# Self-attention, cross-attention, GEGLU, second cross-attention and feed-forward blocks

A Trainium2 kernel in raw Bass, and a series of changes to it. Each change is traced through the code, then its result is given.

The kernel runs five phases, SELF, CROSS, GEGLU, CROSS2 and FFN, each over eight groups of two 128-row tiles, and prepares the next one or two groups while the current one runs. The tensor engine fills rotating PSUM `stage` banks and counts each fill in `full`; the scalar and vector engines empty them and count their copies in `act` and `dve`, while GpSimd does the softmax multiplies, biases, masks and split remainders. `Counts` plays the whole schedule in Python and records the semaphore value that each step must wait for. `wait_stage` lets entry n of `cnt.uses` start only after the copies of entry n - 3, except that the first three entries of a group rely on the waits at the head of `group` and on one `dve` wait at the third entry. A prologue folds the weights for SELF and CROSS and fills the first group's eight key banks before `each_group` starts.

## The inputs

The reference program's inputs, by name, type and shape:

~~~text
x: float32 [32, 64, 128]
ctx_768: float32 [32, 64, 96]
L0_xattn_Wq1: float32 [128, 1024]
L0_xattn_Wk1: float32 [128, 1024]
L0_xattn_Wv1: float32 [128, 1024]
L0_xattn_Wo1: float32 [1024, 128]
L0_xattn_bo1: float32 [128]
L0_xattn_Wq2: float32 [128, 1024]
L0_xattn_Wk2: float32 [96, 1024]
L0_xattn_Wv2: float32 [96, 1024]
L0_xattn_Wo2: float32 [1024, 128]
L0_xattn_bo2: float32 [128]
L0_xattn_Wp: float32 [128, 1024]
L0_xattn_bp: float32 [1024]
L0_xattn_Wf: float32 [512, 128]
L0_xattn_bf: float32 [128]
L0_xattn_g1: float32 [128]
L0_xattn_b1: float32 [128]
L0_xattn_g2: float32 [128]
L0_xattn_b2: float32 [128]
L0_xattn_g3: float32 [128]
L0_xattn_b3: float32 [128]
L1_xattn_Wq: float32 [128, 128]
L1_xattn_bq: float32 [128]
L1_xattn_Wk: float32 [96, 128]
L1_xattn_bk: float32 [128]
L1_xattn_Wv: float32 [96, 128]
L1_xattn_bv: float32 [128]
L1_xattn_Wo: float32 [128, 128]
L1_xattn_bo: float32 [128]
L1_xattn_ln_g: float32 [128]
L1_xattn_ln_b: float32 [128]
L1_xattn_W1: float32 [128, 512]
L1_xattn_b1: float32 [512]
L1_xattn_W2: float32 [512, 128]
L1_xattn_b2: float32 [128]
~~~

## The kernel

This version passes the check below. Parts that the changes do not touch are left out, as marked.

~~~python
import concourse.bass as bass
from concourse import mybir
from contextlib import ExitStack
F32 = mybir.dt.float32
F32R = mybir.dt.float32r
ACT = mybir.ActivationFunctionType
ALU = mybir.AluOpType
AX = mybir.AxisListType
B, N, D, C = 32, 64, 128, 96
H, DH = 16, 64
H1 = D // H
FF = 4 * D
EPS = 1e-5
ROWS = 128
TILES = B * N // ROWS
T = 2
GB = T * ROWS // N
GR = T * ROWS
GROUPS = TILES // T
PAIRS = H // 2
BANK = 512
SELF, CROSS, GEGLU, CROSS2, FFN = range(5)
PHASES = 5
WITH_CTX = (CROSS, CROSS2)
K_BY_DVE = (3, 4)
Z_BY_ACT = (0, 1, 2)
def copiers(kind, i):
    if kind in ("fa", "fb"):
        return 1, 1
    if kind == "wt":
        return (1, 0) if i % 2 == 0 else (0, 1)
    if kind == "k":
        return (0, 1) if i in K_BY_DVE else (1, 0)
    if kind == "z":
        return (2, 0) if i in Z_BY_ACT else (1, 1)
    if kind in ("x", "qk", "at", "up1"):
        return 1, 0
    return 0, 1
class Step:
    def __init__(self, phase, first, turn=None, turns=1):
        self.phase, self.first, self.turn, self.turns = phase, first, turn, turns
        self.parity = first % 2
    def ahead(self, k):
        if self.first + k < GROUPS:
            return Step(self.phase, self.first + k, self.turn, self.turns)
        assert self.turn is None
        return Step(self.phase + 1, self.first + k - GROUPS) if self.phase + 1 < PHASES else None
    def before(self):
        return Step(self.phase, self.first - 1, self.turn, self.turns) if self.first > 0 else None
    def at(self, scale, offset=0):
        if self.turn is None:
            return self.first * scale + offset
        return self.turn * (2 * scale) + (self.first * scale + offset)
class Counts:
    def __init__(self):
# ... lines 56 to 61 left out
        for p in range(PHASES):
            for g in range(GROUPS):
                self.group(p, g)
    def tick(self, name, key, n=1):
        self.total[name] = self.total.get(name, 0) + n
        self.value[(name, *key)] = self.total[name]
    def use(self, kind, p, g, i=0):
        self.tick("full", (kind, p, g, i))
        for name, n in zip(("act", "dve"), copiers("up1" if kind == "up" and p == FFN else kind, i)):
            self.tick(name, (kind, p, g, i), n)
        self.uses.append((kind, p, g, i))
    def fold(self, p):
        for kind, n in (("wt", 6), ("fa", 4), ("fb", 4)):
            for i in range(n):
                self.use(kind, p, 0, i)
    def x(self, p, g):
        if p != CROSS2:
            for name in ("stats", "mean", "rstd", "biased"):
                self.tick(name, (p, g))
            if p == FFN:
                self.tick("summed2", (p, g))
        self.tick("normed", (p, g))
        if p != CROSS2:
            self.tick("high", (p, g))
            self.tick("rest", (p, g))
        if p in WITH_CTX:
            self.tick(f"ctx{g % 2}", (p, g), 16)
            self.tick("ctx_turned", (p, g))
        self.use("x", p, g)
    def p(self, p, g):
        for kind, n in {SELF: [("k", 8)], CROSS: [("k", 8)], CROSS2: [("qk", 1), ("v", 1)]}.get(p, [("up", 4)]):
            for i in range(n):
                self.use(kind, p, g, i)
                if kind == "up" and p == GEGLU:
                    self.tick("gelu", (p, g, i))
        if p == CROSS2:
            for t in range(T):
                self.tick("masked", (p, g, t))
    def group(self, p, g):
        self.start[("act", p, g)] = self.total["act"]
        self.start[("dve", p, g)] = self.total["dve"]
        self.start[("uses", p, g)] = len(self.uses)
        one, two = Step(p, g).ahead(1), Step(p, g).ahead(2)
        if p in (SELF, CROSS):
            for t in range(T):
                self.softmax(p, g, t)
            if one.phase != GEGLU:
                self.p(one.phase, one.first)
            for t in range(T):
                for i in range(4):
                    self.use("z", p, g, 4 * t + i)
                self.turned(p, g, t)
                if t == 0:
                    self.tick("out0", (p, g))
            if one.phase == GEGLU:
                self.p(one.phase, one.first)
            self.x(two.phase, two.first)
            self.use("out1", p, g)
        elif p == CROSS2:
            if one.phase == CROSS2:
                self.p(one.phase, one.first)
            self.softmax(p, g, 1)
            if g > 0:
                self.finish(p, g - 1)
            self.turned(p, g, 0)
            if one.phase == CROSS2:
                self.x(two.phase, two.first)
            self.tick("out0", (p, g))
            self.turned(p, g, 1)
            if one.phase == CROSS2:
                self.softmax(one.phase, one.first, 0)
            self.use("out1", p, g)
            for t in range(T):
                self.tick("norm", (p, g, t))
            if one.phase != CROSS2:
                self.x(two.phase, two.first)
                self.p(one.phase, one.first)
                self.finish(p, g)
        else:
            if one:
                self.p(one.phase, one.first)
            if two:
                self.x(two.phase, two.first)
            self.use("down", p, g)
            if one and one.phase == CROSS2:
                self.softmax(one.phase, one.first, 0)
    def softmax(self, p, g, t):
        for name in ("scores", "max", "shifted", "exp"):
            self.tick(name, (p, g, t))
        if p != CROSS2:
            for name in ("sums", "recip", "probs"):
                self.tick(name, (p, g, t))
    def turned(self, p, g, t):
        for c in range(2):
            self.tick("turned", (p, g, t, c))
        self.tick("pt_act", (p, g, t))
        if p != CROSS2:
            self.tick("pt_dve", (p, g, t))
# ... lines 160 to 170 left out
    def at(self, name, step, *rest, kind=None):
        head = (name,) if kind is None else (name, kind)
        tail = rest if kind is None else (rest or (0,))
        return self.linear(lambda g: self.value[(*head, step.phase, g, *tail)], step)
# ... lines 175 to 178 left out
def attention_blocks(nc, w, out):
    cnt = Counts()
    ctx = ExitStack()
    with ctx:
        def sb(name, shape, dt=F32):
            return ctx.enter_context(nc.sbuf_tensor(name, shape, dt))
        def ps(name, shape):
            return ctx.enter_context(nc.psum_tensor(name, shape, F32))
        def sem(name):
            return ctx.enter_context(nc.semaphore(name))
# ... lines 189 to 235 left out
        BIAS = 100
        FIRST_VECTORS = {G1: "L0_xattn_g1", B1_: "L0_xattn_b1", BIAS + BO1: "L0_xattn_bo1"}
        VECTORS = {G2: "L0_xattn_g2", B2_: "L0_xattn_b2", G3: "L0_xattn_g3", B3_: "L0_xattn_b3", G4: "L1_xattn_ln_g",
# ... lines 239 to 288 left out
        def each_group(eng, body, tail_ffn=2):
            for p in range(PHASES):
                lead, tail = (2 if p == CROSS2 else 0), (tail_ffn if p == FFN else 2)
                for g in range(lead):
                    body(Step(p, g))
                turns = (GROUPS - tail - lead) // 2
                with eng.Fori(0, turns) as turn:
                    body(Step(p, lead, turn, turns))
                    body(Step(p, lead + 1, turn, turns))
                for g in range(GROUPS - tail, GROUPS):
                    body(Step(p, g))
        def halves(ap):
            return ap.rearrange("p (h n) -> p h n", n=N)
# ... lines 302 to 322 left out
        def _(sp):
# ... lines 324 to 366 left out
            def store(step):
                sp.wait_ge(dve, cnt.at("dve", step, kind="down"))
                sp.dma_start(o[:, bass.ds(step.at(T), T), :],
                             row_slice(rows2, step, 0, T).rearrange("p (t d) -> p t d", d=D)).then_inc(stored, 16)
# ... lines 371 to 377 left out
        def _(pe):
# ... lines 379 to 381 left out
            def wait_stage(n, group):
                if group is not None:
                    into = n - cnt.start[("uses", group.phase, group.first)]
                    if into == 2:
                        pe.wait_ge(dve, cnt.start_of("dve", group))
                    if into < 3:
                        return
                elif n < 3:
                    return
                kind, p, g, i = cnt.uses[n - 3]
                turn, turns = (group.turn, group.turns) if group is not None else (None, 1)
                a, v = copiers("up1" if kind == "up" and p == FFN else kind, i)
                if a:
                    pe.wait_ge(act, cnt.at("act", Step(p, g, turn, turns), i, kind=kind))
                if v:
                    pe.wait_ge(dve, cnt.at("dve", Step(p, g, turn, turns), i, kind=kind))
            def three(dst, weights, moving, start=True):
                (wh, wr), (mh, mr) = weights, moving
# ... lines 400 to 402 left out
            def fold(p):
                s0 = Step(p, 0)
                for m, key in enumerate("kqv"):
                    k = C if p == CROSS and key != "q" else D
                    pe.wait_ge(loaded_w[p][key], 16)
                    for c in range(2):
                        n, bank = stage_for("wt", s0, 2 * m + c)
                        wait_stage(n, None)
                        for q in range(4):
                            last = nc.tensor.transpose(bank[:, q * 128:q * 128 + k],
                                                       raw[p][key][0:k, (4 * c + q) * 128:(4 * c + q + 1) * 128],
                                                       ident[0:k, 0:k])
                        last.then_inc(full, 1)
                pe.wait_ge(act, cnt.at("act", s0, 4, kind="wt"))
                pe.wait_ge(dve, cnt.at("dve", s0, 5, kind="wt"))
                k = kdim[p]
                for i in range(4):
                    c, e = divmod(i, 2)
                    n, bank = stage_for("fa", s0, i)
                    wait_stage(n, None)
                    for q in range(4):
                        last = nc.tensor.matmul(bank[0:k, q * D:(q + 1) * D],
                                                turned_w["k"][64 * e:64 * e + 64, 4 * c + q, 0:k],
                                                turned_w["q"][64 * e:64 * e + 64, 4 * c + q, :], start=True, stop=True)
                    last.then_inc(full, 1)
                pe.wait_ge(loaded_w[p]["o"], 16)
                for i in range(4):
                    c, e = divmod(i, 2)
                    n, bank = stage_for("fb", s0, i)
                    wait_stage(n, None)
                    for q in range(4):
                        last = nc.tensor.matmul(bank[0:k, q * D:(q + 1) * D],
                                                turned_w["v"][64 * e:64 * e + 64, 4 * c + q, 0:k],
                                                raw[p]["o"][64 * e:64 * e + 64, (4 * c + q) * D:(4 * c + q + 1) * D],
                                                start=True, stop=True)
                    last.then_inc(full, 1)
            def x_step(s, group):
                n, bank = stage_for("x", s)
                wait_stage(n, group)
                pe.wait_ge(normed, cnt.at("normed", s))
                if s.phase in WITH_CTX:
                    pe.wait_ge(ctx_loaded[s.parity], cnt.at(f"ctx{s.parity}", s))
                    for t in range(T):
                        last = nc.tensor.transpose(bank[0:C, GR + t * ROWS:GR + (t + 1) * ROWS],
# ... lines 447 to 450 left out
                last.then_inc(full, 1)
            def p_step(s, group):
                par = s.parity
                if s.phase != CROSS2:
                    pe.wait_ge(rest, cnt.at("rest", s))
                if s.phase in (SELF, CROSS):
                    k = kdim[s.phase]
                    if s.phase == SELF and group is None:
                        pe.wait_ge(act, cnt.at("act", Step(SELF, 0), 3, kind="fb"))
                        pe.wait_ge(dve, cnt.at("dve", Step(SELF, 0), 3, kind="fb"))
                    for i in range(8):
                        n, bank = stage_for("k", s, i)
                        wait_stage(n, group)
                        for e in range(2):
                            last = three(bank[:, e * GR:(e + 1) * GR],
                                         [m[0:k, 2 * i + e, :] for m in fold_a[s.phase]],
                                         [m[0:k, :] for m in src[par]])
                        last.then_inc(full, 1)
                elif s.phase == CROSS2:
                    n, bank = stage_for("qk", s)
                    wait_stage(n, group)
                    nc.tensor.matmul(bank[:, 0:GR], wq1[:, :], xT[par][:, :], start=True, stop=True)
                    nc.tensor.matmul(bank[:, GR:2 * GR], wk1[:, :], cT[par][:, :], start=True, stop=True)\
                        .then_inc(full, 1)
                    n, bank = stage_for("v", s)
                    wait_stage(n, group)
                    for t in range(T):
                        last = nc.tensor.matmul(bank[:, t * D:(t + 1) * D], cT[par][:, t * ROWS:(t + 1) * ROWS],
                                                wv1[:, :], start=True, stop=True)
                    last.then_inc(full, 1)
                else:
                    if s.turn is None and s.first == 0:
                        pe.wait_ge(rest_w, 1 if s.phase == GEGLU else 2)
                    for i in range(4):
                        n, bank = stage_for("up", s, i)
                        wait_stage(n, group)
                        if s.phase == GEGLU:
                            three(bank[:, 0:GR], [m[:, i * 128:(i + 1) * 128] for m in wp_s], [m[:, :] for m in src[par]])
                            last = three(bank[:, GR:2 * GR], [m[:, FF + i * 128:FF + (i + 1) * 128] for m in wp_s],
                                         [m[:, :] for m in src[par]])
                        else:
                            last = three(bank[:, 0:GR], [m[:, i * 128:(i + 1) * 128] for m in w1_s],
                                         [m[:, :] for m in src[par]])
                        last.then_inc(full, 1)
            def scores_step(s, t):
                if s.phase == CROSS2:
                    pe.wait_ge(masked, cnt.at("masked", s, t))
                stat = (qT if s.phase == CROSS2 else xT)[s.parity]
                for c in range(2):
# ... lines 500 to 504 left out
            def z_step(s, banks):
                k = kdim[s.phase]
                for i in banks:
                    t, e, c = i // 4, i // 2 % 2, i % 2
                    n, bank = stage_for("z", s, i)
                    wait_stage(n, s)
                    last = three(bank[:, :], [m[0:k, t * ROWS:(t + 1) * ROWS] for m in src[s.parity]],
                                 [m[0:k, e, 4 * c:4 * c + 4, :] for m in fold_b[s.phase]])
                    last.then_inc(full, 1)
            def turn_step(s, t):
                if s.phase == CROSS2:
                    pe.wait_ge(exped, cnt.at("exp", s, t))
                else:
                    pe.wait_ge(probs, cnt.at("probs", s, t))
                for c in range(2):
                    for q in range(4):
                        a = 4 * c + q
                        last = nc.tensor.transpose(scp[:, 2 * t + c, q * 128:(q + 1) * 128],
                                                   pr[t][:, a * 128:(a + 1) * 128], ident[:, :])
                    last.then_inc(turned, 1)
            def out_step(s, t):
                if t == 0:
                    bank, done = out0p, out0
                else:
                    n, bank = stage_for("out1", s)
                    wait_stage(n, s)
                    done = full
                pe.wait_ge(pt_act, cnt.at("pt_act", s, t))
                if s.phase != CROSS2:
                    pe.wait_ge(pt_dve, cnt.at("pt_dve", s, t))
                for a in range(PAIRS):
                    if s.phase != CROSS2 and a % 4 == 0:
                        i = 4 * t + 2 + a // 4
                        pe.wait_ge(act, cnt.at("act", s, i, kind="z"))
                        pe.wait_ge(dve, cnt.at("dve", s, i, kind="z"))
                    for b in range(2):
                        if s.phase == CROSS2:
                            v = 2 * (H1 + 1)
                            last = nc.tensor.matmul(bank[64 * b:64 * b + 64, a * v:(a + 1) * v],
                                                    pt[t][:, a, 64 * b:64 * b + 64],
                                                    vb[s.parity][:, 2 * t + b, a, :], start=True, stop=True)
                        else:
                            last = nc.tensor.matmul(bank[64 * b:64 * b + 64, 0:D], pt[t][:, a, 64 * b:64 * b + 64],
                                                    zt[:, 2 * t + b, a, :], start=(a == 0), stop=(a == PAIRS - 1))
                last.then_inc(done, 1)
            def at_step(s, group):
                n, bank = stage_for("at", s)
                wait_stage(n, group)
                pe.wait_ge(dve, cnt.at("dve", s, kind="out1"))
                for t in range(T):
                    last = nc.tensor.transpose(bank[:, t * ROWS:(t + 1) * ROWS], att[:, t, :], ident[:, :])
                last.then_inc(full, 1)
            def wo_step(s, group):
                n, bank = stage_for("wo", s)
                wait_stage(n, group)
                pe.wait_ge(act, cnt.at("act", s, kind="at"))
                for t in range(T):
                    last = nc.tensor.matmul(bank[:, t * D:(t + 1) * D], attT[:, t * ROWS:(t + 1) * ROWS],
                                            wo1[:, :], start=True, stop=True)
                last.then_inc(full, 1)
            def group(s):
                one, two = s.ahead(1), s.ahead(2)
                pe.wait_ge(act, cnt.start_of("act", s))
                pe.wait_ge(dve, cnt.start_of("dve", s) - 1)
                if s.phase in (SELF, CROSS):
                    scores_step(s, 0)
# ... lines 571 to 584 left out
                elif s.phase == CROSS2:
# ... lines 586 to 601 left out
                    if last:
                        x_step(two, s)
                        p_step(one, s)
                        at_step(s, s)
                        wo_step(s, s)
                else:
                    if one:
                        p_step(one, s)
                    if two:
                        x_step(two, s)
                    n, bank = stage_for("down", s)
                    wait_stage(n, s)
                    wd = wf if s.phase == GEGLU else w2
                    for t in range(T):
                        for i in range(FF // 128):
                            last = nc.tensor.matmul(bank[:, t * D:(t + 1) * D],
                                                    hid[s.parity][:, i, t * ROWS:(t + 1) * ROWS], wd[:, i, :],
                                                    start=(i == 0), stop=(i == FF // 128 - 1))
                    last.then_inc(full, 1)
                    if one and one.phase == CROSS2:
                        scores_step(one, 0)
            pe.wait_ge(made_ident, 2)
            fold(SELF)
            x_step(Step(SELF, 0), None)
            x_step(Step(SELF, 1), None)
            fold(CROSS)
            p_step(Step(SELF, 0), None)
            pe.wait_ge(loaded_ffn, 16 * 8)
            each_group(pe, group)
        @block.scalar
        def _(sc):
            def copy(dst, s):
                return nc.scalar.activation(dst, s, ACT.Copy)
            def fold(p):
                s0, k = Step(p, 0), kdim[p]
                for m, key in enumerate("kqv"):
                    kk = k if key != "q" else D
                    sc.wait_ge(full, cnt.at("full", s0, 2 * m, kind="wt"))
                    bank = stage[cnt.bank("wt", s0, 2 * m)]
                    copy(turned_w[key][:, 0:4, 0:kk],
                         bank[:, :].rearrange("p (q k) -> p q k", q=4)[:, :, 0:kk]).then_inc(act, 1)
                for kind, dst in (("fa", fold_a[p]), ("fb", fold_b[p])):
                    for i in range(4):
                        c, e = divmod(i, 2)
                        sc.wait_ge(full, cnt.at("full", s0, i, kind=kind))
                        bank = stage[cnt.bank(kind, s0, i)]
                        copy(parts(kind, dst[0], c, e, k),
                             bank[0:k, :].rearrange("p (q d) -> p q d", q=4)).then_inc(act, 1)
            def x_step(s):
                sc.wait_ge(full, cnt.at("full", s, kind="x"))
# ... lines 652 to 665 left out
                copy(src[s.parity][0][0:k, :], (cT if s.phase == CROSS else xT)[s.parity][:, :]).then_inc(high, 1)
            def p_step(s, which=None):
                par = s.parity
                if s.phase in (SELF, CROSS):
                    for i in which:
                        if i in K_BY_DVE:
                            continue
                        sc.wait_ge(full, cnt.at("full", s, i, kind="k"))
                        copy(*key_copy(s, i)).then_inc(act, 1)
                elif s.phase == CROSS2:
                    sc.wait_ge(full, cnt.at("full", s, kind="qk"))
                    bank = stage[cnt.bank("qk", s)]
                    nc.scalar.activation(qT[par][:, :], bank[:, 0:GR], ACT.Identity, bias=cols[:, BQ:BQ + 1])
                    nc.scalar.activation(kT[par][:, :], bank[:, GR:2 * GR], ACT.Identity,
                                         bias=cols[:, BK:BK + 1]).then_inc(act, 1)
                else:
                    for i in range(4):
                        sc.wait_ge(full, cnt.at("full", s, i, kind="up"))
                        bank = stage[cnt.bank("up", s, i)]
                        if s.phase == GEGLU:
                            if i >= 2:
                                sc.wait_ge(dve, cnt.at("dve", s, i - 2, kind="up"))
                            nc.scalar.activation(ge[i % 2][:, :], bank[:, GR:2 * GR], ACT.Gelu,
                                                 bias=cols[:, BP + 4 + i:BP + 5 + i]).then_inc(gelued, 1)
                        else:
                            nc.scalar.activation(hid[par][:, i, :], bank[:, 0:GR], ACT.Gelu,
                                                 bias=cols[:, BF1 + i:BF1 + i + 1]).then_inc(act, 1)
            def exp_step(s, t):
                sc.wait_ge(shifted, cnt.at("shifted", s, t))
                nc.scalar.activation(pr[t][:, :], pr[t][:, :], ACT.Exp, scale=scale[s.phase]).then_inc(exped, 1)
            def pt_step(s, t):
                banks = 2 if s.phase == CROSS2 else 1
                for c in range(banks):
                    sc.wait_ge(turned, cnt.at("turned", s, t, c))
                    last = copy(pt[t][:, 4 * c:4 * c + 4, :],
                                scp[:, 2 * t + c, :].rearrange("p (q n) -> p q n", q=4))
                last.then_inc(pt_act, 1)
            def z_step(s, banks):
                for i in banks:
                    sc.wait_ge(full, cnt.at("full", s, i, kind="z"))
                    for b in range(2 if i in Z_BY_ACT else 1):
                        copy(*value_copy(s, i, b)).then_inc(act, 1)
            def at_step(s):
                sc.wait_ge(full, cnt.at("full", s, kind="at"))
                copy(attT[:, :], stage[cnt.bank("at", s)][:, 0:GR]).then_inc(act, 1)
            def group(s):
                one, two = s.ahead(1), s.ahead(2)
                if s.phase in (SELF, CROSS):
                    exp_step(s, 0)
                    if one.phase == GEGLU:
                        z_step(s, (0,))
                        exp_step(s, 1)
                        z_step(s, (1, 2))
                    else:
                        p_step(one, range(3))
                        exp_step(s, 1)
                        p_step(one, range(3, 8))
                        z_step(s, (0, 1, 2))
                    pt_step(s, 0)
                    z_step(s, (3, 4, 5, 6))
                    pt_step(s, 1)
                    z_step(s, (7,))
                    if one.phase == GEGLU:
                        p_step(one)
                    x_step(two)
                elif s.phase == CROSS2:
                    before, last = s.before(), one.phase != CROSS2
                    if not last:
                        p_step(one)
                    exp_step(s, 0)
                    if before:
                        at_step(before)
                    pt_step(s, 0)
                    if not last:
                        x_step(two)
                    exp_step(s, 1)
                    pt_step(s, 1)
                    if last:
                        x_step(two)
                        p_step(one)
                        at_step(s)
                else:
                    if one:
                        p_step(one)
                    if two:
                        x_step(two)
# ... lines 752 to 765 left out
        def _(ve):
            def fold_turn(p):
                s0, k = Step(p, 0), kdim[p]
                for m, key in enumerate("kqv"):
# ... lines 770 to 772 left out
                    nc.vector.tensor_copy(turned_w[key][:, 4:8, 0:kk],
                                          bank[:, :].rearrange("p (q k) -> p q k", q=4)[:, :, 0:kk]).then_inc(dve, 1)
            def fold_rest(p, kind, dst):
                s0, k = Step(p, 0), kdim[p]
                for i in range(4):
# ... lines 778 to 780 left out
                    nc.vector.tensor_tensor(parts(kind, dst[1], c, e, k),
                                            bank[0:k, :].rearrange("p (q d) -> p q d", q=4),
                                            parts(kind, dst[0].bitcast(F32), c, e, k), ALU.subtract).then_inc(dve, 1)
            def stats_step(s):
                buf = rows2 if s.phase == FFN else rows
                for t in range(T):
                    last = nc.vector.bn_stats(stats[s.parity][:, t, :], row_slice(buf, s, t))
                last.then_inc(stated, 1)
                ve.wait_ge(stated, cnt.at("stats", s))
                nc.vector.tensor_copy(seen[:, :], stats[s.parity][:, T - 1, 0:1])
                for t in range(T):
                    last = nc.vector.bn_aggr(mv[s.parity][:, t, :], stats[s.parity][:, t, :])
                last.then_inc(meaned, 1)
                ve.wait_ge(meaned, cnt.at("mean", s))
                nc.vector.tensor_scalar(veps[s.parity][:, :], mv[s.parity][:, :, 1], EPS, None, ALU.add)\
                    .then_inc(epsed, 1)
            def norm_step(s):
                if s.phase == CROSS2:
                    nc.vector.tensor_copy(xn[:, :, :], row_slice(rows, s, 0, T).rearrange("p (t d) -> p t d", t=T))\
                        .then_inc(normed, 1)
                    return
                ve.wait_ge(rooted, cnt.at("rstd", s))
                buf = rows2 if s.phase == FFN else rows
                for t in range(T):
                    last = nc.vector.tensor_scalar(xn[:, t, :], row_slice(buf, s, t), mv[s.parity][:, t, 0:1],
                                                   rstd[s.parity][:, t:t + 1], ALU.subtract, ALU.mult)
                last.then_inc(normed, 1)
            def p_step(s, which=range(4)):
                par = s.parity
                if s.phase in (SELF, CROSS):
                    for i in K_BY_DVE:
                        ve.wait_ge(full, cnt.at("full", s, i, kind="k"))
                        nc.vector.tensor_copy(*key_copy(s, i)).then_inc(dve, 1)
                elif s.phase == CROSS2 and which[0] == 0:
                    ve.wait_ge(full, cnt.at("full", s, kind="v"))
                    bank = stage[cnt.bank("v", s)]
                    for t in range(T):
                        for b in range(2):
                            for e in range(2):
                                h = slice(64 * b, 64 * b + 64)
                                v = bank[h, t * D:(t + 1) * D].rearrange("p (a e d) -> p a e d", e=2, d=H1)[:, :, e, :]
                                vv = bias[h, BV, :].rearrange("p (a e d) -> p a e d", e=2, d=H1)[:, :, e, :]
                                last = nc.vector.tensor_tensor(
                                    vb[par][64 * e:64 * e + 64, 2 * t + b, :, e * (H1 + 1):e * (H1 + 1) + H1],
                                    v, vv, ALU.add)
                    last.then_inc(dve, 1)
                elif s.phase == GEGLU:
                    for i in which:
                        ve.wait_ge(gelued, cnt.at("gelu", s, i))
                        bank = stage[cnt.bank("up", s, i)]
                        nc.vector.scalar_tensor_tensor(hid[par][:, i, :], bank[:, 0:GR], cols[:, BP + i:BP + i + 1],
                                                       ge[i % 2][:, :], op0=ALU.add, op1=ALU.mult).then_inc(dve, 1)
            def max_step(s, t):
                ve.wait_ge(scores, cnt.at("scores", s, t))
                sc3 = scp[:, 2 * t:2 * t + 2, :].rearrange("p c (h n) -> p (c h) n", n=N)
                nc.vector.tensor_reduce(mx[:, t, :], sc3, AX.X, ALU.max).then_inc(maxed, 1)
                ve.wait_ge(maxed, cnt.at("max", s, t))
                nc.vector.tensor_tensor(halves(pr[t][:, :]), sc3, mx[:, t, :, None].to_broadcast([ROWS, H, N]),
                                        ALU.subtract).then_inc(shifted, 1)
            def sum_step(s, t):
                ve.wait_ge(exped, cnt.at("exp", s, t))
                nc.vector.tensor_reduce(sm[:, t, :], halves(pr[t][:, :]), AX.X, ALU.add).then_inc(summed, 1)
                ve.wait_ge(summed, cnt.at("sums", s, t))
                nc.vector.reciprocal(rc[:, t, :], sm[:, t, :]).then_inc(recip, 1)
            def z_step(s, banks):
                for i in banks:
                    if i not in Z_BY_ACT:
                        ve.wait_ge(full, cnt.at("full", s, i, kind="z"))
                        nc.vector.tensor_copy(*value_copy(s, i, 1)).then_inc(dve, 1)
            def pt_step(s, t):
                ve.wait_ge(turned, cnt.at("turned", s, t, 1))
                nc.vector.tensor_copy(pt[t][:, 4:8, :],
                                      scp[:, 2 * t + 1, :].rearrange("p (q n) -> p q n", q=4)).then_inc(pt_dve, 1)
            def out_step(s, t):
                if t == 0:
                    ve.wait_ge(out0, cnt.at("out0", s))
                    bank = out0p
                else:
                    ve.wait_ge(full, cnt.at("full", s, kind="out1"))
                    bank = stage[cnt.bank("out1", s)]
                if s.phase == CROSS2:
# ... lines 862 to 864 left out
                    last = nc.vector.tensor_tensor(att[:, t, :].rearrange("p (h v) -> p h v", v=H1), o[:, :, 0:H1],
                                                   rc[:, t, :, None].to_broadcast([ROWS, H, H1]), ALU.mult)
                    if t == 1:
                        last.then_inc(dve, 1)
                else:
                    r = row_slice(rows, s, t)
                    last = nc.vector.tensor_tensor(r, bank[:, 0:D], r, ALU.add)
                    if t == 1:
                        last.then_inc(dve, 1)
            def wo_step(s):
                ve.wait_ge(full, cnt.at("full", s, kind="wo"))
                bank = stage[cnt.bank("wo", s)]
                nc.vector.tensor_tensor(row_slice(rows2, s, 0, T).rearrange("p (t d) -> p t d", t=T),
                                        bank[:, 0:GR].rearrange("p (t d) -> p t d", t=T),
                                        bias[:, None, BO3, :].to_broadcast([ROWS, T, D]), ALU.add).then_inc(dve, 1)
            def group(s):
                one, two = s.ahead(1), s.ahead(2)
                if s.phase in (SELF, CROSS):
                    stats_step(two)
                    max_step(s, 0)
                    max_step(s, 1)
                    if one.phase != GEGLU:
                        p_step(one)
                    sum_step(s, 0)
                    norm_step(two)
                    sum_step(s, 1)
                    z_step(s, (0, 1, 2))
                    pt_step(s, 0)
                    z_step(s, (3, 4))
                    out_step(s, 0)
                    z_step(s, (5, 6))
                    pt_step(s, 1)
                    z_step(s, (7,))
                    if one.phase == GEGLU:
                        p_step(one)
                    out_step(s, 1)
                elif s.phase == CROSS2:
                    before, last = s.before(), one.phase != CROSS2
                    max_step(s, 0)
                    if before:
                        out_step(before, 1)
                    if last:
                        max_step(s, 1)
                    if two.phase == FFN:
                        stats_step(two)
                    norm_step(two)
                    if not last:
                        p_step(one)
                        max_step(s, 1)
                    if before:
# ... lines 915 to 920 left out
                else:
                    if s.phase == GEGLU:
                        if two.phase != CROSS2:
                            stats_step(two)
                        p_step(one, (0, 1))
                        norm_step(two)
                        p_step(one, (2, 3))
# ... lines 928 to 937 left out
                    r = row_slice(rows if s.phase == GEGLU else rows2, s, 0, T)
                    nc.vector.tensor_tensor(r, bank[:, 0:GR], r, ALU.add).then_inc(dve, 1)
            fold_turn(SELF)
            ve.wait_ge(loaded_rows[0], 16)
# ... lines 942 to 956 left out
        def _(gp):
# ... lines 958 to 976 left out
            def rstd_step(s):
                gp.wait_ge(epsed, cnt.at("rstd", s))
                nc.gpsimd.tensor_tensor(rstd[s.parity][:, :], veps[s.parity][:, :], neghalf[:, :], ALU.pow)\
                    .then_inc(rooted, 1)
            def bias_step(s):
                if s.phase == CROSS2:
                    return
                gp.wait_ge(normed, cnt.at("normed", s))
                buf = rows2 if s.phase == FFN else rows
                r = row_slice(buf, s, 0, T)
                r3 = r.rearrange("p (t d) -> p t d", t=T)
                b = {SELF: BO1, CROSS: BO2, GEGLU: BFF, FFN: BLAST}[s.phase]
                nc.gpsimd.tensor_tensor(r3, r3, bias[:, None, b, :].to_broadcast([ROWS, T, D]), ALU.add)\
                    .then_inc(biased, 1)
                if s.phase == FFN:
                    gp.wait_ge(biased, cnt.at("biased", s))
                    nc.gpsimd.tensor_tensor(r, r, row_slice(rows, s, 0, T), ALU.add).then_inc(summed2, 1)
            def rest_step(s):
                if s.phase == CROSS2:
                    return
                k = C if s.phase == CROSS else D
                gp.wait_ge(high, cnt.at("high", s))
                hp, rp = src[s.parity]
                nc.gpsimd.tensor_tensor(rp[0:k, :], (cT if s.phase == CROSS else xT)[s.parity][:, :],
                                        hp.bitcast(F32)[0:k, :], ALU.subtract).then_inc(rest, 1)
            def mask_step(s, group):
                gp.wait_ge(act, cnt.at("act", s, kind="qk"))
                for t in range(T):
                    if group.phase == CROSS2:
                        gp.wait_ge(scores, cnt.at("scores", group, t))
                    for b in (2 * t, 2 * t + 1):
                        last = nc.gpsimd.tensor_tensor(kt[:, b, :, :],
                                                       kT[s.parity][:, None, b * N:(b + 1) * N].to_broadcast([D, H, N]),
                                                       headmask[:, :, None].to_broadcast([D, H, N]), ALU.mult)
                    last.then_inc(masked, 1)
            def group(s):
                one, two = s.ahead(1), s.ahead(2)
                if s.phase != FFN and two.phase != CROSS2:
                    rstd_step(two)
                if s.phase in (SELF, CROSS):
                    bias_step(two)
                    for t in range(T):
                        gp.wait_ge(recip, cnt.at("recip", s, t))
                        nc.gpsimd.tensor_tensor(halves(pr[t][:, :]), halves(pr[t][:, :]),
                                                rc[:, t, :, None].to_broadcast([ROWS, H, N]), ALU.mult).then_inc(probs, 1)
                    rest_step(two)
                else:
                    if one and one.phase == CROSS2:
                        mask_step(one, s)
                    if one is None or one.phase == FFN:
                        three = s.ahead(3)
                        if three:
                            rstd_step(three)
                    if two:
                        rest_step(two)
                        bias_step(two)
            gp.wait_ge(loaded_first, 16 * len(FIRST_VECTORS))
            gp.wait_ge(made_half, 1)
            gp.wait_ge(made_mask, 3)
            gp.wait_ge(made_vb, 6)
            for g in range(2):
                rstd_step(Step(SELF, g))
            for g in range(2):
                bias_step(Step(SELF, g))
                rest_step(Step(SELF, g))
            for n, (whole, s) in enumerate(((wp, wp_s), (w1, w1_s))):
                gp.wait_ge(high_w, n + 1)
# ... lines 1044 to 1046 left out
_OUTS = [((B, N, D), "float32")]
def kernel(**inputs):
# ... lines 1049 to 1054 left out
    for name, value in inputs.items():
        a = _np.ascontiguousarray(value)
        arrays[f"in_{name}_dram"] = a
        aps[name] = nc.dram_tensor(f"in_{name}_dram", a.shape, _mybir.dt.from_np(a.dtype), kind="ExternalInput").ap()
    outs = [nc.dram_tensor(f"out_{i}_dram", shape, _mybir.dt.from_np(_np.dtype(dtype)), kind="ExternalOutput").ap()
# ... lines 1060 to 1064 left out
~~~

## The check

Each version is built for the chip and then run in the instruction-level simulator with its race detector on. The run must end, and the outputs must be finite and agree with the reference within bounds. A version can fail by a data race (a PSUM bank conflict among them), a semaphore race, a deadlock, NaN or inf, wrong values, a read of memory that it has not written, or a refusal by the build. The simulator fills memory that was never written with NaN and refuses most reads of bytes that still belong to an earlier tile.

## Change 1, to the kernel above

~~~diff
--- before.py
+++ after.py
@@ -530,9 +530,9 @@
                     wait_stage(n, s)
                     done = full
                 pe.wait_ge(pt_act, cnt.at("pt_act", s, t))
-                if s.phase != CROSS2:
-                    pe.wait_ge(pt_dve, cnt.at("pt_dve", s, t))
                 for a in range(PAIRS):
+                    if s.phase != CROSS2 and a == 4:
+                        pe.wait_ge(pt_dve, cnt.at("pt_dve", s, t))
                     if s.phase != CROSS2 and a % 4 == 0:
                         i = 4 * t + 2 + a // 4
                         pe.wait_ge(act, cnt.at("act", s, i, kind="z"))
@@ -627,6 +627,7 @@
             fold(CROSS)
             p_step(Step(SELF, 0), None)
             pe.wait_ge(loaded_ffn, 16 * 8)
+            pe.wait_ge(dve, cnt.start[("dve", SELF, 0)])
             each_group(pe, group)
         @block.scalar
         def _(sc):
@@ -711,15 +712,17 @@
             def group(s):
                 one, two = s.ahead(1), s.ahead(2)
                 if s.phase in (SELF, CROSS):
-                    exp_step(s, 0)
                     if one.phase == GEGLU:
+                        exp_step(s, 0)
                         z_step(s, (0,))
                         exp_step(s, 1)
                         z_step(s, (1, 2))
                     else:
-                        p_step(one, range(3))
+                        p_step(one, range(2))
+                        exp_step(s, 0)
+                        p_step(one, range(2, 5))
                         exp_step(s, 1)
-                        p_step(one, range(3, 8))
+                        p_step(one, range(5, 8))
                         z_step(s, (0, 1, 2))
                     pt_step(s, 0)
                     z_step(s, (3, 4, 5, 6))
@@ -883,11 +886,11 @@
                     stats_step(two)
                     max_step(s, 0)
                     max_step(s, 1)
+                    sum_step(s, 0)
                     if one.phase != GEGLU:
                         p_step(one)
-                    sum_step(s, 0)
+                    sum_step(s, 1)
                     norm_step(two)
-                    sum_step(s, 1)
                     z_step(s, (0, 1, 2))
                     pt_step(s, 0)
                     z_step(s, (3, 4))
@@ -1014,11 +1017,11 @@
                 if s.phase != FFN and two.phase != CROSS2:
                     rstd_step(two)
                 if s.phase in (SELF, CROSS):
-                    bias_step(two)
                     for t in range(T):
                         gp.wait_ge(recip, cnt.at("recip", s, t))
                         nc.gpsimd.tensor_tensor(halves(pr[t][:, :]), halves(pr[t][:, :]),
                                                 rc[:, t, :, None].to_broadcast([ROWS, H, N]), ALU.mult).then_inc(probs, 1)
+                    bias_step(two)
                     rest_step(two)
                 else:
                     if one and one.phase == CROSS2:
~~~

The change waits for `pt_dve` at `a == 4` in `out_step`, adds a `dve` wait before `each_group(pe, group)`, and reorders the scalar, vector and GpSimd work of SELF and CROSS groups. Two things are to be checked: whether the matmuls with `a < 4` read only the part of `pt[t]` that `pt_act` covers, and whether the reordered `exp_step`, `sum_step`, `p_step` and `bias_step` waits form no cycle.

Outside CROSS2, scalar `pt_step` copies one bank, `pt[t][:, 4 * c:4 * c + 4, :]` with `c` = 0, and increments `pt_act`; the vector engine copies `pt[t][:, 4:8, :]` and increments `pt_dve`. `out_step` indexes `pt[t]` by `a`. Pairs 0 to 3 follow the `pt_act` wait and pairs 4 to 7 the wait at `a == 4`, so every matmul reads a copied row.

The new `dve` wait asks for 24: 11 increments per fold, twice, plus keys 3 and 4. Key 7's `wait_stage` in the initial `p_step` already asked for key 4, count 24. Inside a group, keys 0 and 1 need no stage wait, and `exp_step(s, 0)` then needs only `shifted` from `max_step`. Vector keys 3 and 4 need scalar copies 0 and 1, made before that exponential. Key 2 precedes `exp_step(s, 1)`; keys 6 and 7 need vector copies 3 and 4, made before `sum_step(s, 1)`. `probs` needs `recip`, while `bias_step(two)` needs `normed`, set after both sums. No circle closes.

Verdict: it passes the check.

Result: the version passed the check.

## Change 2, to the kernel above

~~~diff
--- before.py
+++ after.py
@@ -22,7 +22,7 @@
 SELF, CROSS, GEGLU, CROSS2, FFN = range(5)
 PHASES = 5
 WITH_CTX = (CROSS, CROSS2)
-K_BY_DVE = (3, 4)
+K_BY_DVE = (4, 6)
 Z_BY_ACT = (0, 1, 2)
 def copiers(kind, i):
     if kind in ("fa", "fb"):
@@ -627,6 +627,7 @@
             fold(CROSS)
             p_step(Step(SELF, 0), None)
             pe.wait_ge(loaded_ffn, 16 * 8)
+            pe.wait_ge(dve, cnt.start[("dve", SELF, 0)])
             each_group(pe, group)
         @block.scalar
         def _(sc):
@@ -717,9 +718,9 @@
                         exp_step(s, 1)
                         z_step(s, (1, 2))
                     else:
-                        p_step(one, range(3))
+                        p_step(one, range(4))
                         exp_step(s, 1)
-                        p_step(one, range(3, 8))
+                        p_step(one, range(4, 8))
                         z_step(s, (0, 1, 2))
                     pt_step(s, 0)
                     z_step(s, (3, 4, 5, 6))
@@ -883,11 +884,11 @@
                     stats_step(two)
                     max_step(s, 0)
                     max_step(s, 1)
+                    sum_step(s, 0)
                     if one.phase != GEGLU:
                         p_step(one)
-                    sum_step(s, 0)
+                    sum_step(s, 1)
                     norm_step(two)
-                    sum_step(s, 1)
                     z_step(s, (0, 1, 2))
                     pt_step(s, 0)
                     z_step(s, (3, 4))
@@ -1014,11 +1015,11 @@
                 if s.phase != FFN and two.phase != CROSS2:
                     rstd_step(two)
                 if s.phase in (SELF, CROSS):
-                    bias_step(two)
                     for t in range(T):
                         gp.wait_ge(recip, cnt.at("recip", s, t))
                         nc.gpsimd.tensor_tensor(halves(pr[t][:, :]), halves(pr[t][:, :]),
                                                 rc[:, t, :, None].to_broadcast([ROWS, H, N]), ALU.mult).then_inc(probs, 1)
+                    bias_step(two)
                     rest_step(two)
                 else:
                     if one and one.phase == CROSS2:
~~~

The change gives key banks 4 and 6 to the vector engine, adds a `dve` wait before `each_group(pe, group)`, and reorders the SELF and CROSS work on three engines. Two things are to be checked: whether the first group's scores and bank reuse come after the vector copy of key bank 6, and whether `sum_step` ahead of `p_step` leaves the `stage` banks and `exped` free of a circular wait.

Each fold gives the vector engine 3 + 4 + 4 = 11 increments, so the initial copies of key banks 4 and 6 bring `dve` to 23 and 24. Two folds of 14 stage uses and two `x` uses come first, so key 6 is entry 36 and entry 39 retakes its bank. Entry 39 has `into` 1, where `wait_stage` returns, and the head of `group` asks `dve` for no more than `cnt.start_of("dve", s) - 1`, or 23. The added wait asks for 24 before any group starts, so scores and bank reuse follow key 6.

The vector engine runs both `max_step` calls, `sum_step(s, 0)`, keys 4 and 6, then `sum_step(s, 1)`. Scalar issues `exp_step(s, 0)`, keys 0 to 3, `exp_step(s, 1)`, keys 5 and 7. Filling banks 4, 5 and 6 needs copies 1, 2 and 3, all ahead of `exp_step(s, 1)`; filling bank 7 needs copy 4, which stands ahead of the second sum. Each exponential waits for a `shifted` that precedes every sum, so no circle closes.

Verdict: it passes the check.

Result: the version passed the check.

## Change 3, on top of change 2

~~~diff
--- before.py
+++ after.py
@@ -22,7 +22,7 @@
 SELF, CROSS, GEGLU, CROSS2, FFN = range(5)
 PHASES = 5
 WITH_CTX = (CROSS, CROSS2)
-K_BY_DVE = (4, 6)
+K_BY_DVE = (3, 4)
 Z_BY_ACT = (0, 1, 2)
 def copiers(kind, i):
     if kind in ("fa", "fb"):
@@ -627,7 +627,6 @@
             fold(CROSS)
             p_step(Step(SELF, 0), None)
             pe.wait_ge(loaded_ffn, 16 * 8)
-            pe.wait_ge(dve, cnt.start[("dve", SELF, 0)])
             each_group(pe, group)
         @block.scalar
         def _(sc):
~~~

The change returns the vector engine's key banks to 3 and 4 and removes the `dve` wait before `each_group(pe, group)`. Two things are to be checked: whether the tensor engine's remaining waits order the first group's scores after both vector key copies, and whether the scalar split `range(4)`, `range(4, 8)` still copies every other key bank without a circular wait on `exped`.

The two folds give `dve` 22 increments, and the initial copies of keys 3 and 4 bring it to 23 and 24. `group` opens with a wait for `cnt.start_of("dve", s) - 1`, which is 23 and covers key 3 only. Key 7 is entry 37 of `cnt.uses`, and in `p_step(Step(SELF, 0), None)` its `wait_stage` looks up entry 34, key 4. `copiers` gives that key to the vector engine, so the tensor engine waits for 24 before it issues key 7. The first `scores_step` stands later in that stream and follows both copies.

Scalar `p_step` skips the indices in `K_BY_DVE`: `range(4)` copies keys 0, 1 and 2, and `range(4, 8)` copies 5, 6 and 7. Keys 0 to 2 enter at `into` 0 to 2 and need only counts set before this group, so `exp_step(s, 1)` is reached. Vector keys 3 and 4 need scalar copies 0 and 1 and the first exponential. Keys 6 and 7 need copies 3 and 4, made ahead of `sum_step(s, 1)`. No circular wait arises.

Verdict: it passes the check.

Result: the version passed the check.

## Change 4, on top of change 2

~~~diff
--- before.py
+++ after.py
@@ -22,8 +22,8 @@
 SELF, CROSS, GEGLU, CROSS2, FFN = range(5)
 PHASES = 5
 WITH_CTX = (CROSS, CROSS2)
-K_BY_DVE = (4, 6)
-Z_BY_ACT = (0, 1, 2)
+K_BY_DVE = (4, 5)
+Z_BY_ACT = (0, 1)
 def copiers(kind, i):
     if kind in ("fa", "fb"):
         return 1, 1
~~~

The change moves the vector engine's second key bank from 6 to 5 and gives it one half of value bank 2. Two things are to be checked: whether the wait for `z` bank 2 in `out_step` covers both engines' halves in `zt`, and whether the first group's scores and bank reuse come after the initial vector copy of key bank 5.

Bank 2 is no longer in `Z_BY_ACT`, so `copiers` returns (1, 1) for it. Scalar `z_step` copies half 0 and increments `act` once; vector `z_step` copies half 1 through `value_copy(s, i, 1)` and increments `dve` once. At `a` = 0 and t = 0, `out_step` computes `i` = 2 and waits on both semaphores for that bank. Banks 0 and 1 add two `act` increments each ahead of it, as the scalar stream does. Both halves are in `zt` before the first matmul reads them.

The folds bring `dve` to 22, key 4 to 23 and key 5 to 24. Key 5 is entry 35, and entry 38 retakes its bank with `into` 0, where `wait_stage` returns. The wait at the head of `group` is 23. The line before `each_group(pe, group)` asks for 24, so scores and entry 38 both follow the copy. Keys 4 and 5 are filled by the initial `p_step` after scalar copies 1 and 2, so that count is reached with no group issued.

Verdict: it passes the check.

Result: the version passed the check.

## Change 5, on top of change 1

~~~diff
--- before.py
+++ after.py
@@ -22,8 +22,8 @@
 SELF, CROSS, GEGLU, CROSS2, FFN = range(5)
 PHASES = 5
 WITH_CTX = (CROSS, CROSS2)
-K_BY_DVE = (3, 4)
-Z_BY_ACT = (0, 1, 2)
+K_BY_DVE = (5, 6)
+Z_BY_ACT = (0,)
 def copiers(kind, i):
     if kind in ("fa", "fb"):
         return 1, 1
@@ -1017,11 +1017,11 @@
                 if s.phase != FFN and two.phase != CROSS2:
                     rstd_step(two)
                 if s.phase in (SELF, CROSS):
+                    bias_step(two)
                     for t in range(T):
                         gp.wait_ge(recip, cnt.at("recip", s, t))
                         nc.gpsimd.tensor_tensor(halves(pr[t][:, :]), halves(pr[t][:, :]),
                                                 rc[:, t, :, None].to_broadcast([ROWS, H, N]), ALU.mult).then_inc(probs, 1)
-                    bias_step(two)
                     rest_step(two)
                 else:
                     if one and one.phase == CROSS2:
~~~

The change gives key banks 5 and 6 and one half of value banks 1 and 2 to the vector engine, and puts `bias_step(two)` back before the `probs` multiplies. Two things are to be checked: whether `norm_step(two)` can increment `normed` without needing `probs` of the current group, and whether the `dve` wait before `each_group(pe, group)` covers the initial copies of key banks 5 and 6.

The vector `group` runs `stats_step(two)`, both `max_step` calls, `sum_step(s, 0)`, `p_step(one)`, `sum_step(s, 1)` and then `norm_step(two)`. `norm_step` waits for `rooted`, and GpSimd issues `rstd_step(two)` ahead of `bias_step(two)`, needing only `epsed` from `stats_step`. The sums wait for `exped`, which rests on `shifted`. Keys 5 and 6 need scalar copies 2 and 3, which stand between the two exponentials. `probs` is waited for in `turn_step`. The kernel above makes its vector key copies ahead of both sums and passes, so the tensor engine must fill the next group's keys, all in one `p_step` call, ahead of `turn_step`. So `normed` is set with no `probs` increment, and the multiplies can follow `bias_step(two)`.

The vector engine makes 11 increments in each fold, 22 in all, then 23 with key 5 and 24 with key 6. `cnt.start_of("dve", s) - 1` would cover key 5 alone. The wait before `each_group(pe, group)` asks for 24. The first scores, and entries 38 and 39 that retake the banks of entries 35 and 36, stand after it in the tensor engine's stream.

Verdict: it passes the check.

Result: the version passed the check.

## Change 6, on top of change 4

~~~diff
--- before.py
+++ after.py
@@ -23,7 +23,7 @@
 PHASES = 5
 WITH_CTX = (CROSS, CROSS2)
 K_BY_DVE = (4, 5)
-Z_BY_ACT = (0, 1)
+Z_BY_ACT = (0, 4)
 def copiers(kind, i):
     if kind in ("fa", "fb"):
         return 1, 1
@@ -627,7 +627,6 @@
             fold(CROSS)
             p_step(Step(SELF, 0), None)
             pe.wait_ge(loaded_ffn, 16 * 8)
-            pe.wait_ge(dve, cnt.start[("dve", SELF, 0)])
             each_group(pe, group)
         @block.scalar
         def _(sc):
~~~

The change makes the scalar engine copy both halves of value bank 4 in place of bank 1, and removes the `dve` wait before `each_group(pe, group)`. Two things are to be checked: whether the `act` and `dve` counts for `z` match the copies each engine's `z_step` issues, and whether the tensor engine's remaining waits order the first group's scores and bank reuse after the vector copy of key bank 5.

`copiers` returns (2, 0) for `z` banks 0 and 4 and (1, 1) for the other six, so the `z` banks of a group add 10 to `act` and 6 to `dve`. Scalar `z_step` issues two copies for banks 0 and 4 and one for each other bank, 10 in all; vector `z_step` skips banks 0 and 4 and issues 6. Both take the banks in index order, so these counts match.

The folds leave `dve` at 22; key 4 makes 23 and key 5 makes 24. In the initial `p_step`, key 7 is entry 37 and its `wait_stage` looks up entry 34, key 4, which is 23. `group` asks for `cnt.start_of("dve", s) - 1`, again 23, and its `act` wait counts scalar work only. `scores_step(s, 0)` is issued next and reads `kt`, where key 5 supplies heads 10 and 11. Entry 38 also retakes the bank of entry 35 at `into` 0 without a wait, but the scores stand earlier in the stream. The scores matmul reads `kt` unordered with the vector copy of key 5, which is a data race.

Verdict: it fails with a data race.

Result: the version failed with a data race.

~~~text
RaceCondition: Single-core race (core 0)
READ(kt) without proper synchronization with prior op WRITE(kt) which is DVE instruction #40, but this READ is only synchronized with DVE instructions through #39.
Prior Instruction I-3945 : DVE TensorCopy wait:S[stage_full]>=36 out=[dt.float32@kt_set+640:[[4096, 128], [64, 2], [1024, 4], [1, 64]]] in=[dt.float32@stage2_set:[[512, 128], [1, 512]]]  update:S[stage_copied_dve]++1
Current Instruction I-457 :  PE Matmult out=[dt.float32@scp_set+512:[[2048, 64], [1, 512]]] in=[dt.float32@kt_set+512:[[4096, 128], [1, 512]], dt.float32@xT0_set:[[256, 128], [1, 64]]] start_tensor_calc=True stop_tensor_calc=True tile_size=(128, 64) tile_position=(0, 0) 
~~~

## Change 7, on top of change 2

~~~diff
--- before.py
+++ after.py
@@ -22,7 +22,7 @@
 SELF, CROSS, GEGLU, CROSS2, FFN = range(5)
 PHASES = 5
 WITH_CTX = (CROSS, CROSS2)
-K_BY_DVE = (4, 6)
+K_BY_DVE = (4, 5)
 Z_BY_ACT = (0, 1, 2)
 def copiers(kind, i):
     if kind in ("fa", "fb"):
~~~

The change moves the vector engine's second key bank from 6 to 5, so the scalar engine copies bank 6. Two things are to be checked: whether the first group's scores and bank reuse come after the initial vector copy of key bank 5, and whether the scalar `p_step(one, range(4, 8))` and the vector `p_step(one)` can drain the `stage` banks without a circular wait.

The folds give `dve` 22 increments, the initial copy of key 4 makes 23 and that of key 5 makes 24. Key 5 is entry 35, since two folds of 14 uses and two `x` uses come before key 0. Entry 38 retakes its bank at `into` 0, where `wait_stage` returns, and the head of `group` asks for 23. The line before `each_group(pe, group)`, kept from the version it starts from, asks for `cnt.start[("dve", SELF, 0)]`, 24. The first scores and entry 38 follow it, so both come after the copy.

In a group, scalar copies keys 0 to 3 between the two exponentials and keys 6 and 7 after them. The vector engine copies keys 4 and 5 after `sum_step(s, 0)`. Banks 4, 5 and 6 are filled once scalar copies 1, 2 and 3 are made; bank 7 needs vector copy 4, and `z` bank 0 needs vector copy 5. Of the group's scalar work, the vector copies need nothing later than copy 2, which is ahead of `exp_step(s, 1)` and `range(4, 8)`. No wait runs back to a later step, so the banks drain.

Verdict: it passes the check.

Result: the version passed the check.

## Change 8, on top of change 7

~~~diff
--- before.py
+++ after.py
@@ -23,7 +23,7 @@
 PHASES = 5
 WITH_CTX = (CROSS, CROSS2)
 K_BY_DVE = (4, 5)
-Z_BY_ACT = (0, 1, 2)
+Z_BY_ACT = (0,)
 def copiers(kind, i):
     if kind in ("fa", "fb"):
         return 1, 1
@@ -627,7 +627,6 @@
             fold(CROSS)
             p_step(Step(SELF, 0), None)
             pe.wait_ge(loaded_ffn, 16 * 8)
-            pe.wait_ge(dve, cnt.start[("dve", SELF, 0)])
             each_group(pe, group)
         @block.scalar
         def _(sc):
~~~

The change gives the vector engine one half of value banks 1 and 2 and removes the `dve` wait before `each_group(pe, group)`. Two things are to be checked: whether the wait at `cnt.start_of("dve", s) - 1` and the `stage` waits order the first group's scores and bank reuse after the vector copy of key bank 5, and whether the `out_step` waits cover both engines' halves in `zt`.

Each fold gives the vector engine 3 + 4 + 4 = 11 increments, so `dve` stands at 22 before the keys; key 4 makes 23 and key 5 makes 24. In the initial `p_step`, key 7 is entry 37 and its `wait_stage` looks up entry 34, key 4, asking for 23. `group` then asks for `cnt.start_of("dve", s) - 1`, also 23. The `act` wait beside it counts scalar copies, and key 5 is not among them. `scores_step(s, 0)` is issued next and reads `kt`, whose heads 10 and 11 come from key 5. No wait orders that read after the vector write. Entry 38 retakes the bank of entry 35 at `into` 0, also unguarded, but it stands later in the stream than the scores.

At `out_step`, `i` = 4 * t + 2 and 4 * t + 3 have `copiers` (1, 1), and both `act` and `dve` are waited for, so the halves in `zt` are covered. The race is on `kt`, where the first group's scores can read key 5 before the vector engine has written it.

Verdict: it fails with a data race.

Result: the version failed with a data race.

~~~text
RaceCondition: Single-core race (core 0)
READ(kt) without proper synchronization with prior op WRITE(kt) which is DVE instruction #40, but this READ is only synchronized with DVE instructions through #39.
Prior Instruction I-3953 : DVE TensorCopy wait:S[stage_full]>=36 out=[dt.float32@kt_set+640:[[4096, 128], [64, 2], [1024, 4], [1, 64]]] in=[dt.float32@stage2_set:[[512, 128], [1, 512]]]  update:S[stage_copied_dve]++1
Current Instruction I-457 :  PE Matmult out=[dt.float32@scp_set+512:[[2048, 64], [1, 512]]] in=[dt.float32@kt_set+512:[[4096, 128], [1, 512]], dt.float32@xT0_set:[[256, 128], [1, 64]]] start_tensor_calc=True stop_tensor_calc=True tile_size=(128, 64) tile_position=(0, 0) 
~~~

## Change 9, on top of change 5

~~~diff
--- before.py
+++ after.py
@@ -627,7 +627,6 @@
             fold(CROSS)
             p_step(Step(SELF, 0), None)
             pe.wait_ge(loaded_ffn, 16 * 8)
-            pe.wait_ge(dve, cnt.start[("dve", SELF, 0)])
             each_group(pe, group)
         @block.scalar
         def _(sc):
@@ -1017,11 +1016,11 @@
                 if s.phase != FFN and two.phase != CROSS2:
                     rstd_step(two)
                 if s.phase in (SELF, CROSS):
-                    bias_step(two)
                     for t in range(T):
                         gp.wait_ge(recip, cnt.at("recip", s, t))
                         nc.gpsimd.tensor_tensor(halves(pr[t][:, :]), halves(pr[t][:, :]),
                                                 rc[:, t, :, None].to_broadcast([ROWS, H, N]), ALU.mult).then_inc(probs, 1)
+                    bias_step(two)
                     rest_step(two)
                 else:
                     if one and one.phase == CROSS2:
~~~

The change removes the `dve` wait before `each_group(pe, group)` and moves `bias_step(two)` after the `probs` multiplies. Two things are to be checked: whether `bias_step(two)` still updates `rows` before `out_step` for that group reads it, and whether the tensor engine's remaining waits order the first group's scores and bank reuse after the vector copies of key banks 5 and 6.

`bias_step(two)` changes the `rows` of a group two ahead. In SELF and CROSS, that group's `out_step` waits for `out0` or `out1`, whose matmuls follow `turn_step` and its wait for the same group's `probs`. GpSimd issues those multiplies two groups later over all 128 partitions. The Trainium skill ("GPSIMD Engine Reference") says that a core starts an instruction when its share of the one before is done, and that completion needs all eight cores. The addition is therefore finished before `out_step` reads `rows`. A GEGLU group has no `out_step`; for GEGLU groups 0 and 1, whose `bias_step` this branch issues, the `up` fills wait for `rest`, which GpSimd issues after the bias, also over 128 partitions.

The folds bring `dve` to 22; key 5 makes 23 and key 6 makes 24. In the initial `p_step`, keys 6 and 7 wait for entries 33 and 34, keys 3 and 4, which are scalar copies. `group` asks for `cnt.start_of("dve", s) - 1`, 23, so key 5 is covered and key 6 is not. `scores_step(s, 0)` follows and reads `kt`, whose heads 12 and 13 come from key 6. Entry 39 retakes the bank of entry 36 unguarded too, but later in the stream. The scores race with the vector write of key 6 to `kt`.

Verdict: it fails with a data race.

Result: the version failed with a data race.

~~~text
RaceCondition: Single-core race (core 0)
READ(kt) without proper synchronization with prior op WRITE(kt) which is DVE instruction #40, but this READ is only synchronized with DVE instructions through #39.
Prior Instruction I-3953 : DVE TensorCopy wait:S[stage_full]>=37 out=[dt.float32@kt_set+768:[[4096, 128], [64, 2], [1024, 4], [1, 64]]] in=[dt.float32@stage0_set:[[512, 128], [1, 512]]]  update:S[stage_copied_dve]++1
Current Instruction I-457 :  PE Matmult out=[dt.float32@scp_set+512:[[2048, 64], [1, 512]]] in=[dt.float32@kt_set+512:[[4096, 128], [1, 512]], dt.float32@xT0_set:[[256, 128], [1, 64]]] start_tensor_calc=True stop_tensor_calc=True tile_size=(128, 64) tile_position=(0, 0) 
~~~
